# A change to a kernel

A Trainium2 kernel in raw Bass. Each change is traced through the code before it is run; then its result is given, and at the end why.

## The inputs

From the reference program:

~~~python
kernel_name = 'mk_conv_preact_d4_conv_nchw256_e988b3'
~~~

The reference program's inputs, by name, type and shape:

~~~text
x: float32 [4, 256, 64, 64]
L0_conv_conv_w: float32 [256, 256]
L0_conv_bn1_g: float32 [256]
L0_conv_bn1_b: float32 [256]
L0_conv_bn1_m: float32 [256]
L0_conv_bn1_v: float32 [256]
L0_conv_dw_w: float32 [256, 1, 3, 3]
L0_conv_dw_b: float32 [256]
L0_conv_dwbn_g: float32 [256]
L0_conv_dwbn_b: float32 [256]
L0_conv_dwbn_m: float32 [256]
L0_conv_dwbn_v: float32 [256]
L0_conv_off_w: float32 [72, 256]
L0_conv_off_b: float32 [72]
L0_conv_mask_w: float32 [36, 256]
L0_conv_mask_b: float32 [36]
L0_conv_inproj_w: float32 [256, 256]
L0_conv_inproj_b: float32 [256]
L0_conv_outproj_w: float32 [256, 256]
L0_conv_outproj_b: float32 [256]
L0_conv_bn2_g: float32 [256]
L0_conv_bn2_b: float32 [256]
L0_conv_bn2_m: float32 [256]
L0_conv_bn2_v: float32 [256]
L0_conv_se_down_w: float32 [64, 256]
L0_conv_se_down_b: float32 [64]
L0_conv_se_up_w: float32 [256, 64]
L0_conv_se_up_b: float32 [256]
L0_conv_fc1_w: float32 [1024, 256]
L0_conv_fc1_b: float32 [1024]
L0_conv_fc2_w: float32 [256, 1024]
L0_conv_fc2_b: float32 [256]
L1_conv_base_kernel: float32 [8, 32, 32, 3, 3]
L1_conv_ap_w1: float32 [64, 256]
L1_conv_ap_b1: float32 [64]
L1_conv_ap_w2: float32 [8, 64]
L1_conv_ap_b2: float32 [8]
L1_conv_meta_w1: float32 [64, 256]
L1_conv_meta_b1: float32 [64]
L1_conv_meta_w2: float32 [256, 64]
L1_conv_meta_b2: float32 [256]
L2_conv_w_qkv: float32 [1536, 256]
L2_conv_w_out: float32 [256, 512]
L2_conv_b_out: float32 [256]
L2_conv_gamma: float32 [256]
L2_conv_beta: float32 [256]
L3_conv_w_hw: float32 [64, 4, 3, 3]
L3_conv_b_hw: float32 [64]
L3_conv_s_hw: float32 []
L3_conv_w_w: float32 [64, 4, 1, 11]
L3_conv_b_w: float32 [64]
L3_conv_s_w: float32 []
L3_conv_w_h: float32 [64, 4, 11, 1]
L3_conv_b_h: float32 [64]
L3_conv_s_h: float32 []
~~~

## The kernel

This version passes the check below. Parts that the changes do not touch are left out, as marked.

~~~python
from contextlib import ExitStack
import concourse.bass as bass
from concourse import mybir
ALU = mybir.AluOpType
ACT = mybir.ActivationFunctionType
AX_X = mybir.AxisListType.X
F32 = mybir.dt.float32
F16 = mybir.dt.float16
U32 = mybir.dt.uint32
B, C, H, W = 4, 256, 64, 64
P = 128
KC = C // P
HW = H * W
CHUNK = 512
ROWS = CHUNK // W
CHUNKS = HW // CHUNK
PAIRS = CHUNKS // 2
SUBS = CHUNK // P
TILES = HW // P
G, K2 = 4, 9
GC = C // G
PTS = G * K2
CORNERS = 4
# ... lines 24 to 31 left out
MAGIC = 12582912.0
TAB_ROWS = W + HW
TAB_STORES = 2
YPITCH = W + 2
YPLANE = (H + 2) * YPITCH
SETS, SC = 4, 64
HALFP = HW // 2
L3_STEPS = 4
PAIR_ROWS = H // 2 // L3_STEPS
PH_PITCH, PH_SIZE = W, (H // 2 + 5) * W
PW_PITCH, PW_SIZE = W + 5, (H // 2) * (W + 5) + 16
PX_PITCH, PX_SIZE = W + 1, (H // 2 + 1) * (W + 1) + 8
IMG2 = 9 * 1024
L3_TAPS_H = [(d, 0) for d in range(-2, 4)]
L3_TAPS_W = [(0, dx) for dx in range(-5, 6)]
L3_TAPS_X = [(d, dx) for d in (0, 1) for dx in (-1, 0, 1)]
# ... lines 48 to 53 stand in the diff
        ("bn2_g", 2), ("bn2_b", 2), ("bn2_m", 2), ("bn2_v", 2),
        ("outproj_b", 2), ("fc1_b", 8), ("fc2_b", 2), ("se_down_b", 1), ("se_up_b", 2),
        ("ap_b1", 1), ("ap_b2", 2), ("meta_b1", 1), ("meta_b2", 2),
        ("b_out", 2), ("gamma", 2), ("beta", 2), ("l3_b", 4), ("l3_s", 3),
        ("inproj_row", 256), ("om_row", 3 * PTS), ("ident", P), ("gavg", P), ("gavg2", P), ("dw_taps", K2), ("tap_x", K2), ("tap_y", K2), ("tap_nx", K2),
        ("gx_base", PTS), ("gy_base", TILES * K2), ("g_base", PTS)]
# ... lines 60 to 64 left out
A_CONV, A_INP, A_OM, A_DW = 0, 512, 1024, 1024 + 2 * 3 * PTS
# ... lines 66 to 75 left out
R_SIZE = R_ME2 + C
# ... lines 77 to 81 left out
class Own:
    def __init__(self, eng, sem):
        self.eng, self.sem, self.n, self.at, self.k = eng, sem, 0, 0, 0
    def enter(self, it, per):
        self.at, self.per, self.k = it * per, per, 0
    def leave(self, times):
        assert self.k == self.per, (self.k, self.per)
        self.n += self.per * times
        self.at, self.k = 0, 0
    def link(self, ins):
        self.k += 1
        ins.then_inc(self.sem, 1)
        self.eng.wait_ge(self.sem, self.at + (self.n + self.k))
    def settle(self):
        self.n, self.k = self.n + self.k, 0
def network_kernel(nc, x, par, wa, wr, wf, wq, w3, out):
    ctx = ExitStack()
    with ctx:
# ... lines 100 to 104 left out
        def sem(name):
            if name not in sems:
                sems[name] = ctx.enter_context(nc.semaphore(name))
            return sems[name]
# ... lines 109 to 120 left out
        idx = sb("idx", [P, 2, TILES * PTS], U32)
        idx_stage = sb("idx_stage", [P, 2, 2 * PTS], U32)
        wt = sb("wt", [P, TILES * PTS * CORNERS])
        dbuf = sb("dbuf", [P, 4, C])
        img1 = sb("img1", [P, KC * HW])
        img2 = sb("img2", [P, IMG2])
        cb = sb("cb", [P, 4 * 1024])
# ... lines 128 to 130 left out
        PS = ctx.enter_context(nc.psum_tensor("PS", [P, 8, 512], F32))
        def v(name, k=None, rows=P):
            a, w = COL[name]
            return params[0:rows, a:a + w] if k is None else params[0:rows, a + k:a + k + 1]
# ... lines 135 to 141 left out
        eps_c, one_c, neg_one = small(1), small(1), small(1)
        bnv, bninv, bnsh = small(6), small(6), small(6)
        cb1 = small(2)
        rsum, xmean, s_hid, s_z, s_e, s_g, s_ga, s_gc = (small(2) for _ in range(8))
# ... lines 146 to 151 left out
        kmax, cmax, knew, kneg, kdif, kalpha, ksum, esum = (small(KH) for _ in range(8))
        qmax, qsum = small(32), small(32)
        pooled = small(2)
        o_mv, o_sd, o_rs = small(4), small(2), small(1)
        e_mv, e_ms, e_gm = small(8), small(8), small(8)
        e_sq, e_var, e_sd, e_s, e_t, e_s1 = (small(SETS) for _ in range(6))
# ... lines 158 to 167 stand in the diff
        def chunk_of(t, k, c):
            return seg(t, c * CHUNK + k * HW, CHUNK)
        def padded(k, c, dy, dx):
            return seg(img2, c * (ROWS * YPITCH) + (k * YPLANE + dy * YPITCH + dx), ROWS * YPITCH)\
                .rearrange("p (r x) -> p r x", x=YPITCH)[:, :, 0:W]
        x3 = [ring[:].rearrange("p g c -> p (g c)")[:, 0:KC * HW], img1[:]]
        SIZES = (PH_SIZE, PW_SIZE, PX_SIZE)
        FIRST = [sum(SIZES[:f]) for f in range(4)]
        padf = [img2[:, FIRST[f]:FIRST[f + 1]] for f in range(3)]
        hold = [[wb_sb[:, FIRST[f]:FIRST[f + 1]] for f in range(3)],
                [wt[:, FIRST[f]:FIRST[f + 1]] for f in range(2)] + [img2[:, FIRST[3]:FIRST[3] + PX_SIZE]]]
# ... lines 179 to 184 left out
        obuf = [cb[:, j * HALFP:(j + 1) * HALFP] for j in range(2)] \
            + [idx[:].rearrange("p j n -> p (j n)")[:, 0:HALFP].bitcast(F32)]
        PAD_FORM = ((PH_PITCH, 2, 0), (PW_PITCH, 0, 5), (PX_PITCH, 0, 1))
        def pair_rows(s, j, form, part, d, dx):
            pitch, top, left = PAD_FORM[form]
            return seg(pads[j][form][part], s * (PAIR_ROWS * pitch) + ((top + d) * pitch + left + dx), PAIR_ROWS * pitch)\
                .rearrange("p (r x) -> p r x", x=pitch)[:, :, 0:W]
        def interior(form, late=0):
            pitch, top, left = PAD_FORM[form]
            at = (top + late) * pitch + left
            return padf[form][:, at:at + H // 2 * pitch].rearrange("p (r x) -> p r x", x=pitch)[:, :, 0:W]
        def by_parity(ap):
            return ap.rearrange("p (two r x) -> p two r x", two=2, x=W)
        def from_rows(ap):
            return ap.rearrange("p (r two x) -> p two r x", two=2, x=W)
# ... lines 200 to 205 left out
        def done(eng, name, n):
            eng.wait_ge(sem(name), n + (START + 1))
# ... lines 208 to 212 left out
        store_sems = [f"{name}{h}" for name in ("y_stored", "t_stored", "o_stored") for h in range(2)] \
# ... lines 214 to 216 left out
        class Barrier:
            def __init__(self, eng, me):
                self.eng, self.me, self.n = eng, me, 0
            def __call__(self):
                self.n += 1
                if self.me == "sp":
                    self.eng.sem_inc(sem("sp_phase"), 1)
# ... lines 224 to 234 left out
        class Stream:
# ... lines 236 to 252 left out
            def extra(self, gi, after=None):
                t = self.taken.get(gi, 0)
                for g in range(G):
                    self.unit(gi, t, g, 0)
                if after:
                    after(gi, t, 1)
                self.taken[gi] = t + 1
            def rest(self, eng, gi, after=None):
                first = self.taken.get(gi, 0)
                if first < TILES:
                    with eng.Fori(0, TILES - first) as i:
                        for g in range(G):
                            self.unit(gi, i + first, g, 0)
                        if after:
                            after(gi, i + first, 1)
                self.taken[gi] = TILES
        @block.gpsimd
        def _(pool):
            def unit(b, t, g, stage, at):
                pool.wait_ge(sem("ring_free"), t * G + (b * TILES * G + g + 1))
                pool.sem_inc(sem("unit_begun"), 1)
                for p in range(K2):
                    nc.gpsimd.indirect_dma_start(
                        out=ring[:, g, p * CORNERS * GC:(p + 1) * CORNERS * GC], out_offset=None,
                        in_=tab[b], in_offset=bass.IndirectOffsetOnAxis(
                            ap=idx_stage[:, stage, at + g * K2 + p:at + g * K2 + p + 1], axis=0),
                    ).then_inc(sem(f"gathered{g}"), 16)
            def quad(b, i, last):
                for stage in range(2):
                    pool.wait_ge(sem("idx_staged"), i * 2 + (b * TILES // 2 + stage + 1))
                    for h in range(2):
                        t = i * 4 + (2 * stage + h)
                        for g in range(G):
                            if h == 1 and g == G - 1 and not (last and stage == 1):
                                pool.wait_ge(sem("ring_free"), t * G + (b * TILES * G + g + 1))
                                nc.gpsimd.tensor_copy(idx_stage[:, 1 - stage, :], seg(idx[:, b % 2, :], t * PTS + PTS, 2 * PTS))\
# ... lines 289 to 298 stand in the diff
            for name in two_deep:
                sp.sem_inc(sem(name), START)
            for name in ("cS", "cQT"):
                sp.sem_inc(sem(name), 1)
            sp.sem_inc(sem("ring_free"), G)
            barrier = Barrier(sp, "sp")
            loads = {"wa": 0, "wb": 0}
            def store_sums(b, first, n):
                for j in range(n):
                    t = first + j
                    sp.wait_ge(sem("ring_free"), t * G + ((b * TILES + 1) * G + G))
                    sp.dma_start(d_dram[b][bass.ds(t, 1)].rearrange("a p c -> (a p) c"), dbuf[:, j, :])\
                        .then_inc(sem("d_stored"), 16)
            stream = Stream(lambda *u: None)
            def load_indices(b):
                sp.dma_start(idx[:, b % 2, :], idx_dram[b]).then_inc(sem("idx_loaded"), 16)
            def load_weights(b):
                sp.dma_start(wt[:], w_dram[b]).then_inc(sem("wt_loaded"), 16)
# ... lines 317 to 319 left out
            def chunks(part, gi, body, last_body=None, sums_first=False):
                def turn(i, run, streaming=True):
                    if not sums_first:
                        run(i)
                    if gi is not None and streaming:
                        store_sums(gi, i * TURNS[part] + stream.taken.get(gi, 0), TURNS[part])
                    if sums_first:
                        run(i)
                turns = PAIRS - 1 if last_body else PAIRS
                with sp.Fori(0, turns) as i:
                    turn(i, body)
                if last_body:
                    turn(turns, last_body, part != "L2b")
                stream.ended(part, gi, turns if part == "L2b" else PAIRS)
            def A(b, gi):
                if b == 0:
                    sp.dma_start(params[:], par).then_inc(sem("par_loaded"), 16)
                for k in range(KC):
                    sp.dma_start(img1[:, k * HW:(k + 1) * HW], x_img[b][:, k, :]).then_inc(sem(f"x_loaded{k}"), 16)
                load_pack("wa", wa_sb, wa)
# ... lines 340 to 346 stand in the diff
                    pieces = [(t, first, slot) for t in tab for slot in range(2) for first in (slot * HW, slot * HW + W // 2)]
                    for (t, first, slot), name in zip(pieces, store_sems + ["pads_stored"] * (len(pieces) - len(store_sems))):
                        sp.dma_start(t.rearrange("(g r) (s c) -> s r g c", g=G, s=2)[slot][first:first + W // 2],
                                     dbuf[0:W // 2, 0, 0:GC].unsqueeze(1).to_broadcast([W // 2, G, GC])).then_inc(sem(name), 16)
                    for name in store_sems:
                        sp.wait_ge(sem(name), 16)
                    sp.wait_ge(sem("pads_stored"), 16 * (len(pieces) - len(store_sems)))
                barrier()
                def body(i):
                    for h in range(2):
                        n, c = i * 2 + (b * CHUNKS + h), i * 2 + h
                        done(sp, "aY", n)
# ... lines 359 to 361 left out
                    for h in range(2):
                        n, c = i * 2 + (b * CHUNKS + h), i * 2 + h
                        done(sp, "aXE", n)
                        rows_at = tab[b].rearrange("(g r) c -> r g c", g=G)
                        for slot in range(2):
                            sp.dma_start(rows_at[bass.ds(c * CHUNK + (1 - slot) * W, CHUNK)][:, :, slot * GC:(slot + 1) * GC]
                                         .rearrange("(p s) g c -> p s g c", s=SUBS),
# ... lines 369 to 384 stand in the diff
                if b == 1:
                    load_indices(b)
                if gi is not None:
                    stream.extra(gi, store_sums)
                barrier()
            def F(b, gi):
# ... lines 391 to 403 left out
                def f1_last(i):
                    sp.wait_ge(sem("d_stored"), 16 * B * TILES + 16)
                    f1(i)
                if b < B - 1:
                    chunks("F1", gi, f1)
                else:
                    assert stream.taken[gi] == TILES - PAIRS
                    sp.wait_ge(sem("d_stored"), 16 * (B * TILES - PAIRS) + 16)
                    chunks("F1", gi, f1, f1_last, sums_first=True)
# ... lines 413 to 432 left out
            def L2(b, gi):
# ... lines 434 to 468 left out
                for h in range(2):
                    sp.wait_ge(sem(f"o_stored{h}"), 64 * PAIRS * (b + 1) + 16)
# ... lines 471 to 482 left out
            def L3():
# ... lines 484 to 492 left out
                def store(b, q, first, n):
                    for par in range(2):
                        dst = out[b][q * SC:(q + 1) * SC].rearrange("c (r two) x -> two c r x", two=2)[par]
                        src = x3[b % 2][par * SC:(par + 1) * SC, q * HALFP + first * W:q * HALFP + (first + n) * W]
                        sp.dma_start(dst[:, first:first + n, :], rows(src)).then_inc(sem(f"out_stored{q}"), 16)
# ... lines 498 to 521 left out
            for phase, b, gi in plan:
                if phase == "REST":
# ... lines 524 to 526 left out
                    sp.wait_ge(sem("d_stored"), 16 * TILES * (gi + 1) + 16)
# ... lines 528 to 537 left out
        def _(pe):
# ... lines 539 to 549 left out
            def loop(body):
                with pe.Fori(0, PAIRS) as i:
                    body(i)
            def A(b):
# ... lines 554 to 593 left out
                def a2(i, last_pair=False):
                    for h in range(2):
                        n, c = i * 2 + (b * CHUNKS + h), i * 2 + h
                        if not last_pair:
                            done(pe, "dZ", n)
                            depthwise(c + 2, h)
                        done(pe, "dT", n)
                        room(pe, "dE", n)
                        for s in range(SUBS):
                            for k in range(KC):
                                last = mm(PS[:, 4 + h, s * 3 * PTS:(s + 1) * 3 * PTS],
                                          ych[h][:, k * CHUNK + s * P:k * CHUNK + (s + 1) * P],
                                          om[:, k * 3 * PTS:(k + 1) * 3 * PTS], k == 0, k == KC - 1)
                        last.then_inc(sem("dO"), 1)
# ... lines 608 to 614 left out
            def F(b):
# ... lines 616 to 654 left out
                def f2(i):
                    for h in range(2):
                        n, c = i * 2 + (b * CHUNKS + h), i * 2 + h
                        def up(q):
                            room(pe, "gZ", n * 4 + q)
                            for j in range(2):
                                for k in range(KC):
                                    at = k * 4 * C + (2 * q + j) * P
# ... lines 663 to 665 left out
                        def down(q):
# ... lines 667 to 670 left out
                            for j in range(2):
                                for oc in range(KC):
                                    at = (2 * q + j) * C + oc * P
# ... lines 674 to 686 left out
            def L1(b):
# ... lines 688 to 702 left out
                def l1(i):
                    for h in range(2):
                        n, c = i * 2 + (b * CHUNKS + h), i * 2 + h
                        room(pe, "lX", n)
                        for k in range(KC):
                            for tap in range(K2):
                                at = R_SIZE + (k * K2 + tap) * P
# ... lines 710 to 714 left out
            def L2(b):
# ... lines 716 to 733 left out
                def la(i, last_pair=False):
                    for h in range(2):
# ... lines 736 to 780 left out
                        for half in range(2):
                            if not final:
                                pe.wait_ge(sem("cE"), n * 2 + (3 + half))
# ... lines 784 to 823 left out
            def L3():
# ... lines 825 to 828 left out
                def convolve(b, half, form):
# ... lines 830 to 832 left out
                    with pe.Fori(0, 2) as i:
                        if b or half:
                            pe.wait_ge(sem("eX"), i + (b * 12 + half * 6 + form * 2 - 5))
# ... lines 836 to 859 left out
        def _(act):
            barrier = Barrier(act, "act")
            count = {"gn": 0}
            def A_(o, i, f, **kw):
                return nc.scalar.activation(o, i, f, **kw)
            def loop(func, body):
                nc.scalar.preload_act_table(func)
                with act.Fori(0, PAIRS) as i:
                    body(i)
            def deviation():
                count["gn"] += 1
                act.wait_ge(sem("gn_var"), count["gn"])
                A_(gsd, gvar, ACT.Sqrt, bias=eps_c).then_inc(sem("gn_sd"), 1)
            def A(b):
                if b == 0:
                    act.wait_ge(sem("bn_var"), 1)
                    A_(bnv, bnv, ACT.Sqrt, bias=eps_c).then_inc(sem("bn_sd"), 1)
                deviation()
                barrier()
                def a1(i):
                    for h in range(2):
                        n = i * 2 + (b * CHUNKS + h)
                        m = i + b * PAIRS
                        done(act, "aC", n)
# ... lines 884 to 886 left out
                        for oc in range(KC):
                            last = A_(ych[h][:, oc * CHUNK:(oc + 1) * CHUNK], PS[:, 2 * h + oc, :], ACT.Identity,
                                      bias=cb1[:, oc:oc + 1], scale=bninv[:, oc:oc + 1])
                        last.then_inc(sem("aZ"), 1)
                    for h in range(2):
                        n, c = i * 2 + (b * CHUNKS + h), i * 2 + h
                        done(act, "aY", n)
# ... lines 894 to 896 left out
                loop(ACT.Identity, a1)
                barrier()
                for h in range(2):
                    act.wait_ge(sem(f"y_stored{h}"), 16 * KC * PAIRS * (b + 1) + 16)
                def a2(i):
                    for h in range(2):
                        n = i * 2 + (b * CHUNKS + h)
                        done(act, "dD", n)
                        room(act, "dO", n)
                        A_(ych[h][:, 0:CHUNK], PS[:, 2 * h, :], ACT.Identity, bias=bnsh[:, 2:3], scale=bninv[:, 2:3])
# ... lines 907 to 927 stand in the diff
                    for h in range(2):
                        n = i * 2 + (b * CHUNKS + h)
                        done(act, "fT", n)
                        room(act, "fO", n)
                        A_(i2[4 + h], PS[:, 2 * h:2 * h + 2, :].rearrange("p k n -> p (k n)"), ACT.Copy)\
                            .then_inc(sem("fC"), 1)
                    for h in range(2):
                        n, c = i * 2 + (b * CHUNKS + h), i * 2 + h
                        done(act, "fR", n)
                        for k in range(KC):
                            A_(chunk_of(img1, k, c), chunk_of(img1, k, c), ACT.Identity,
                               accum_out=seg(rsums, c + k * CHUNKS, 1))
                loop(ACT.Identity, f1)
                barrier()
                act.wait_ge(sem("se_z"), b + 1)
                A_(s_e, s_z, ACT.Exp, scale=-1.0).then_inc(sem("se_exp"), 1)
                barrier()
                def f2(i):
                    for h in range(2):
                        n = i * 2 + (b * CHUNKS + h)
                        for q in range(4):
                            done(act, "gH", n * 4 + q)
                            room(act, "gB", n * 4 + q)
                            for j in range(2):
                                last = A_(i2[4 + q % 2][:, j * CHUNK:(j + 1) * CHUNK], PS[:, 2 * (q % 2) + j, :], ACT.Identity,
                                          bias=fb[:, 2 * q + j:2 * q + j + 1])
                            last.then_inc(sem("gZ"), 1)
                loop(ACT.Identity, f2)
                barrier()
            def L1(b):
# ... lines 958 to 960 left out
                A_(mz, mz, ACT.Exp, scale=-1.0).then_inc(sem("l1_tanh"), 1)
# ... lines 962 to 976 left out
            def L2(b):
# ... lines 978 to 980 left out
                def normalised(c, h):
                    for k in range(KC):
                        last = A_(i2[h][:, k * CHUNK:(k + 1) * CHUNK], chunk_of(img1, k, c), ACT.Identity,
                                  bias=gn_t[:, k:k + 1], scale=gn_s[:, k:k + 1])
                    last.then_inc(sem("cXN"), 1)
                def exponentials(n):
                    act.wait_ge(sem("cS"), n + 1)
                    for half in range(2):
                        act.wait_ge(sem("cM"), n * 2 + (1 + half))
# ... lines 990 to 994 left out
                def la(i, last_pair=False):
                    for h in range(2):
                        n, c = i * 2 + (b * CHUNKS + h), i * 2 + h
                        act.wait_ge(sem("cX"), n + 1)
                        A_(cb[:, 0:SUBS * C], PS[:, 0:2, :].rearrange("p a n -> p (a n)"), ACT.Copy).then_inc(sem("cXT"), 1)
                        for s in range(SUBS):
# ... lines 1001 to 1003 left out
                            if s < 2:
                                act.wait_ge(sem("cQs"), n * 2 + (1 + s))
                                A_(QS[:, s * 1024:(s + 1) * 1024], QS[:, s * 1024:(s + 1) * 1024], ACT.Exp).then_inc(sem("cQe"), 1)
# ... lines 1007 to 1011 left out
                        for half in range(2):
                            act.wait_ge(sem("cQT"), n * 2 + (2 + half))
# ... lines 1014 to 1042 left out
            def L3():
                act.wait_ge(sem("o_var"), 1)
                A_(o_sd, o_mv.rearrange("p (k s) -> p s k", s=2)[:, 1, :], ACT.Sqrt, bias=eps_c).then_inc(sem("o_sd_ready"), 1)
                act.wait_ge(sem("o_bn_biased"), 1)
                def scaled(b):
                    for q in range(SETS):
                        m = b * SETS + q
                        act.wait_ge(sem(f"e_o{m % OBUFS}"), 16 * (m // OBUFS + 1))
                        at = q % 2 * KC + q // 2
                        A_(obuf[m % OBUFS], obuf[m % OBUFS], ACT.Identity, bias=obn4[:, SETS + at:SETS + at + 1], scale=obn4[:, at:at + 1])\
                            .then_inc(sem("eB"), 1)
                def normalised(b):
                    act.wait_ge(sem("e_var_ready"), b + 1)
                    A_(e_sd, e_var, ACT.Sqrt, bias=eps_c).then_inc(sem("e_sd_ready"), 1)
# ... lines 1057 to 1086 left out
        def _(dve):
            vec = nc.vector
            barrier = Barrier(dve, "dve")
            own = Own(dve, sem("dve_own"))
# ... lines 1091 to 1095 left out
            def unit(b, t, g, j):
                dve.wait_ge(sem(f"gathered{g}"), t * (16 * K2) + 16 * K2 * (b * TILES + 1))
                n = K2 * CORNERS // PARTS
                for part in range(PARTS):
                    rg = ring[:, g, part * n * GC:(part + 1) * n * GC].rearrange("p (k c) -> p k c", c=GC)
                    weights = seg(wt, t * (PTS * CORNERS) + (g * PARTS + part) * n, n)
                    last = vec.tensor_tensor(rg, rg, weights.unsqueeze(2).to_broadcast([P, n, GC]), ALU.mult)
                last.then_inc(sem("weighted"), 1)
                dve.wait_ge(sem("weighted"), t * G + (b * TILES * G + g + 1))
                if g == 0:
                    dve.wait_ge(sem("d_stored"), t * 16 + (16 * b * TILES + 16 - 16 * j))
                vec.tensor_reduce(dbuf[:, j, g * GC:(g + 1) * GC], ring[:, g, :].rearrange("p (k c) -> p c k", c=GC),
                                  AX_X, ALU.add).then_inc(sem("ring_free"), 1)
            stream = Stream(unit)
            def chunks(part, gi, per, body, last_body=None, sums_first=False):
                if gi is not None:
                    dve.wait_ge(sem("wt_loaded"), 16 * (gi + 1))
                turns = PAIRS - 1 if last_body else PAIRS
                own.settle()
                with dve.Fori(0, turns) as i:
                    own.enter(i, per)
                    stream.begin(part, gi, i)
                    if sums_first:
                        stream.finish()
                    body(i)
                    stream.finish()
                own.leave(turns)
                if last_body:
                    stream.begin(part, None if part == "L2b" else gi, turns)
                    last_body(turns)
                    stream.finish()
                stream.ended(part, gi, turns if part == "L2b" else PAIRS)
# ... lines 1128 to 1157 left out
            def clear_borders():
                for k in range(KC):
                    pl = img2[:, k * YPLANE:(k + 1) * YPLANE]
# ... lines 1161 to 1163 left out
            def setup():
                vec.memset(dbuf[:, 0, :], 0.0).then_inc(sem("zeros"), 1)
                vec.memset(eps_c, EPS)
                vec.memset(one_c, 1.0)
                vec.memset(neg_one, -1.0)
                dve.wait_ge(sem("par_loaded"), 16)
                for j, nm in enumerate(("bn1", "dwbn", "bn2")):
# ... lines 1171 to 1173 left out
                link(vec.reciprocal(bninv, bnv))
                for j, nm in enumerate(("bn1", "dwbn", "bn2")):
                    last = vec.tensor_tensor(bninv[:, 2 * j:2 * j + 2], bninv[:, 2 * j:2 * j + 2], v(nm + "_g"), ALU.mult)
                link(last)
                for j, nm in enumerate(("bn1", "dwbn", "bn2")):
                    last = vec.tensor_tensor(bnsh[:, 2 * j:2 * j + 2], bninv[:, 2 * j:2 * j + 2], v(nm + "_m"), ALU.mult)
                link(last)
                for j, nm in enumerate(("bn1", "dwbn", "bn2")):
                    last = vec.tensor_tensor(bnsh[:, 2 * j:2 * j + 2], v(nm + "_b"), bnsh[:, 2 * j:2 * j + 2], ALU.subtract)
                link(last)
                link(vec.tensor_tensor(gsq[:, 0:2], bninv[:, 2:4], v("dw_b"), ALU.mult))
                link(vec.tensor_tensor(bnsh[:, 2:4], bnsh[:, 2:4], gsq[:, 0:2], ALU.add))
            def A(b, gi):
                if b == 0:
                    setup()
# ... lines 1189 to 1197 stand in the diff
                dve.wait_ge(sem("a_bias"), b + 1)
                link(vec.tensor_tensor(cb1, PS[:, 6, 0:2], bninv[:, 0:2], ALU.mult))
                vec.tensor_tensor(cb1, cb1, bnsh[:, 0:2], ALU.add)
                for k in range(KC):
                    w_ = wa_sb[:, A_CONV + k * C:A_CONV + (k + 1) * C]
                    last = vec.tensor_scalar(w_, w_, gn_s[:, k:k + 1], None, ALU.mult)
                link(last)
                barrier()
                def a1(i):
                    for h in range(2):
                        n = i * 2 + (b * CHUNKS + h)
                        stream.give(1, 4)
                        done(dve, "aZ", n)
                        leaky(ych[h], ych[h]).then_inc(sem("aY"), 1)
                    for h in range(2):
                        n, m = i * 2 + (b * CHUNKS + h), i + b * PAIRS
                        done(dve, "aX", n)
                        dve.wait_ge(sem(f"t_stored{h}"), m * (16 * TAB_STORES) + 16)
                        vec.tensor_tensor(xpt[h].rearrange("p (s c) -> p s c", s=SUBS),
                                          PS[:, 4 + 2 * h:6 + 2 * h, :].rearrange("p a (s c) -> p (a s) c", s=2),
                                          v("inproj_row").unsqueeze(1).to_broadcast([P, SUBS, C]), ALU.add)\
                            .then_inc(sem("aXE"), 1)
                chunks("A1", gi, 0, a1)
                barrier()
                OM = img1[:, 0:TILES * 3 * PTS]
                def depthwise(i, streaming=True):
                    for tap in range(K2):
                        w_ = v("dw_taps", tap)
                        for h in range(2):
                            acc, src = rows(dwacc[h]), padded(1, i * 2 + h, tap // 3, tap % 3)
# ... lines 1228 to 1233 left out
                        if streaming and tap % 4 == 3:
                            stream.give(1, 16)
                    last.then_inc(sem("dW"), 1)
                def a2(i, last_pair=False):
                    for h in range(2):
                        n = i * 2 + (b * CHUNKS + h)
                        done(dve, "dZ", n)
                        leaky(ych[h], ych[h]).then_inc(sem("dT"), 1)
                        stream.give(1, 16)
                    if not last_pair:
                        depthwise(i + 1)
                    for h in range(2):
                        n, c = i * 2 + (b * CHUNKS + h), i * 2 + h
                        done(dve, "dO", n)
                        vec.tensor_tensor(seg(OM, c * (SUBS * 3 * PTS), SUBS * 3 * PTS).rearrange("p (s c) -> p s c", s=SUBS),
# ... lines 1249 to 1316 stand in the diff
                    for h in range(2):
                        n, m, c = i * 2 + (b * CHUNKS + h), i + b * PAIRS, i * 2 + h
                        stream.give(1, 4)
                        done(dve, "fO", n)
                        dve.wait_ge(sem(f"fY{h}"), m * 16 + 16)
                        for oc in range(KC):
                            last = vec.scalar_tensor_tensor(out=chunk_of(img1, oc, c), in0=PS[:, 4 + 2 * h + oc, :],
# ... lines 1324 to 1327 left out
                        stream.give(1, 4)
                chunks("F1", gi, 0, f1, sums_first=b == B - 1)
# ... lines 1330 to 1332 left out
                link(vec.tensor_reduce(rsum, rsums.rearrange("p (k c) -> p k c", k=KC), AX_X, ALU.add))
# ... lines 1334 to 1343 left out
                link(vec.reciprocal(s_g, s_g))
# ... lines 1345 to 1455 left out
            def L2(b, gi):
# ... lines 1457 to 1466 left out
                def maximum(n):
                    for half in range(2):
                        s2 = slice(2 * half, 2 * half + 2)
                        dve.wait_ge(sem("cK"), n * 2 + (1 + half))
# ... lines 1471 to 1474 left out
                        dve.wait_ge(sem("cM"), n * 2 + (1 + half))
                        last = vec.tensor_copy(kmax[:, s2], knew[:, s2])
                    link(last)
                def la(i, last_pair=False):
                    for h in range(2):
                        n = i * 2 + (b * CHUNKS + h)
                        for half in range(2):
                            q3 = PS[:, 2 - 2 * half:4 - 2 * half, :].rearrange("p s (a d) -> p (s a) d", d=DH)
                            mx = qmax[:, half * 16:(half + 1) * 16]
                            dve.wait_ge(sem("cQ"), n * 2 + (1 + half))
                            link(vec.tensor_reduce(mx, q3, AX_X, ALU.max))
                            dve.wait_ge(sem("cQT"), n * 2 + 1)
                            vec.tensor_tensor(QS[:, half * 1024:(half + 1) * 1024].rearrange("p (a d) -> p a d", d=DH), q3,
                                              mx.unsqueeze(2).to_broadcast([P, 16, DH]), ALU.subtract).then_inc(sem("cQs"), 1)
# ... lines 1489 to 1493 left out
                        vec.tensor_tensor(qs3, qs3, qsum.unsqueeze(2).to_broadcast([P, 32, DH]), ALU.mult).then_inc(sem("cQn"), 1)
# ... lines 1495 to 1535 left out
            def quantise():
                loaded("wa")
                at = 0
# ... lines 1539 to 1546 left out
            def L3():
# ... lines 1548 to 1556 left out
                vec.tensor_tensor(o_sh, v("beta"), o_sh, ALU.subtract).then_inc(sem("o_bn_ready"), 1)
                vec.memset(img2[:, 0:FIRST[3]], 0.0).then_inc(sem("e_cleared"), 1)
                bias = v("l3_b")
                dve.wait_ge(sem("o_bn_moved"), 64)
                shift = obn4[:, SETS:].rearrange("p (j k) -> p j k", j=2)
                vec.tensor_tensor(shift, shift, bias.rearrange("p (k j) -> p j k", j=2), ALU.add).then_inc(sem("o_bn_biased"), 1)
# ... lines 1563 to 1595 left out
                def finish(b, half, form):
                    for i in range(2):
                        k = b * 12 + half * 6 + form * 2 + i
                        dve.wait_ge(sem("eC"), k + 1)
                        at = (form + 1) * HALFP + (half * 2 + i) * CHUNK
# ... lines 1601 to 1729 left out
~~~

## The check

Each version is built for the chip and then run in the instruction-level simulator with its race detector on. The run must end, and the outputs must be finite and agree with the reference within bounds. A version can fail by a data race, a semaphore race, a deadlock, NaN or inf, wrong values, a read of memory that it has not written, or a refusal by the build. The simulator fills memory that was never written with NaN and refuses most reads of bytes that still belong to an earlier tile.

## Change 1, to the kernel above

~~~diff
--- before.py
+++ after.py
@@ -48,6 +48,7 @@
 L3_TAPS = len(L3_TAPS_H) + len(L3_TAPS_W) + len(L3_TAPS_X)
 START = 2
 OBUFS = 3
+HALF = TILES // 2
 PARTS = 4
 VECS = [("bn1_g", 2), ("bn1_b", 2), ("bn1_m", 2), ("bn1_v", 2),
         ("dwbn_g", 2), ("dwbn_b", 2), ("dwbn_m", 2), ("dwbn_v", 2), ("dw_b", 2),
@@ -158,10 +159,22 @@
         o_bn = small(2 * KC)
         obn4 = small(2 * SETS)
         assert used[0] <= 496, used[0]
+        def count_of(b, half):
+            return 1 + half if b == 0 else b + 2
+        def terms(b, half):
+            if b == 0:
+                n = HALF * PTS
+                slots = [img1[:, TILES * 3 * PTS + j * n:TILES * 3 * PTS + (j + 1) * n] for j in range(8)]
+                at = TILES * 3 * PTS + 8 * n
+                return slots, [img1[:, at + j * HALF * G:at + (j + 1) * HALF * G] for j in range(2)]
+            n = TILES * PTS
+            return [img1[:, 3456 + j * n:3456 + (j + 1) * n] for j in range(4)] \
+                + [img2[:, 4608 + j * n:4608 + (j + 1) * n] for j in range(4)], \
+                [cb[:, j * TILES * G:(j + 1) * TILES * G] for j in range(2)]
         coef = cb[:, 0:KC * K2 * K2]
         ych = [cb[:, h * 1024:(h + 1) * 1024] for h in range(2)]
         xpt = [cb[:, (2 + h) * 1024:(3 + h) * 1024] for h in range(2)]
-        dwacc = [img1[:, TILES * 3 * PTS + h * CHUNK:TILES * 3 * PTS + (h + 1) * CHUNK] for h in range(2)]
+        dwacc = [PS[:, 2 * h + 1, :] for h in range(2)]
         i2 = [img2[:, j * 1024:(j + 1) * 1024] for j in range(9)]
         def seg(t, start, n):
             return t[:, bass.ds(start, n)]
@@ -289,10 +302,21 @@
                                     .then_inc(sem("idx_staged"), 1)
                             unit(b, t, g, stage, h * PTS)
             for b in range(B):
-                pool.wait_ge(sem("idx_loaded"), 16 * (b + 1))
+                if b == 0:
+                    for h in range(2):
+                        pool.wait_ge(sem(f"t_stored{h}"), 16 * TAB_STORES * PAIRS + 16)
+                    pool.wait_ge(sem("idx_made"), 1)
+                else:
+                    pool.wait_ge(sem("idx_loaded"), 16 * (b + 1))
                 nc.gpsimd.tensor_copy(idx_stage[:, 0, :], idx[:, b % 2, 0:2 * PTS]).then_inc(sem("idx_staged"), 1)
-                with pool.Fori(0, TILES // 4 - 1) as i:
-                    quad(b, i, False)
+                first = 0
+                if b == 0:
+                    first = HALF // 4 - 1
+                    with pool.Fori(0, first) as i:
+                        quad(b, i, False)
+                    pool.wait_ge(sem("idx_loaded"), 16)
+                with pool.Fori(0, TILES // 4 - 1 - first) as i:
+                    quad(b, i + first, False)
                 quad(b, TILES // 4 - 1, True)
         @block.sync
         def _(sp):
@@ -340,7 +364,7 @@
                 if b == B - 1:
                     load_pack("wb", wb_sb, wf)
                 if gi is not None:
-                    for _ in range(1 if b == B - 1 else 2):
+                    for _ in range(B - 1 - b):
                         stream.extra(gi, store_sums)
                 if b == 0:
                     sp.wait_ge(sem("zeros"), 1)
@@ -369,16 +393,20 @@
                                          xpt[h].rearrange("p (s g c) -> p s g c", s=SUBS, g=G)).then_inc(sem(f"t_stored{h}"), 16)
                 chunks("A1", gi, body)
                 barrier()
-                chunks("A2", gi, lambda i: None)
+                if gi is not None:
+                    chunks("A2", gi, lambda i: None)
                 for h in range(2):
                     sp.wait_ge(sem(f"y_stored{h}"), 16 * KC * PAIRS * (b + 1) + 16)
                     sp.wait_ge(sem(f"t_stored{h}"), 16 * TAB_STORES * PAIRS * (b + 1) + 16)
-                barrier()
                 if b == 0:
+                    for _ in range(2):
+                        stream.extra(0, store_sums)
+                    barrier()
                     barrier()
                     return
-                sp.wait_ge(sem("idx_made"), b + 1)
-                sp.wait_ge(sem("w_made"), b + 1)
+                barrier()
+                sp.wait_ge(sem("idx_made"), count_of(b, 1))
+                sp.wait_ge(sem("w_made"), count_of(b, 1))
                 sp.dma_start(w_dram[b], img2[:, 0:TILES * PTS * CORNERS]).then_inc(sem("w_stored"), 16)
                 sp.dma_start(idx_dram[b], img1[:, 0:TILES * PTS].bitcast(U32)).then_inc(sem("w_stored"), 16)
                 sp.wait_ge(sem("w_stored"), 32 * b)
@@ -907,21 +935,33 @@
                         act.wait_ge(sem("dW"), i + (b * PAIRS + 1))
                         A_(ych[h][:, CHUNK:], dwacc[h], ACT.Identity, bias=bnsh[:, 3:4], scale=bninv[:, 3:4])\
                             .then_inc(sem("dZ"), 1)
-                loop(ACT.Identity, a2)
-                barrier()
-                T = lambda j: img1[:, 3456 + j * 1152:3456 + (j + 1) * 1152] if j < 4 else \
-                    img2[:, 4608 + (j - 4) * 1152:4608 + (j - 3) * 1152]
-                act.wait_ge(sem("dx_dy"), b + 1)
-                A_(T(2), T(0), ACT.Abs, bias=neg_one)
-                A_(T(3), T(1), ACT.Abs, bias=neg_one)
-                A_(T(0), T(0), ACT.Abs)
-                A_(T(1), T(1), ACT.Abs).then_inc(sem("act_own"), 1)
-                act.wait_ge(sem("act_own"), b * 1 + 1)
-                for j in (0, 1, 2, 3):
-                    last = A_(T(j), T(j), ACT.Relu, bias=one_c, scale=-1.0)
-                last.then_inc(sem("hats"), 1)
-                act.wait_ge(sem("logit_less"), b + 1)
-                A_(T(6), T(6), ACT.Exp).then_inc(sem("mask_exp"), 1)
+                def hats(half):
+                    t_, _ = terms(b, half)
+                    nth = count_of(b, half)
+                    act.wait_ge(sem("dx_dy"), nth)
+                    A_(t_[2], t_[0], ACT.Abs, bias=neg_one)
+                    A_(t_[3], t_[1], ACT.Abs, bias=neg_one)
+                    A_(t_[0], t_[0], ACT.Abs)
+                    A_(t_[1], t_[1], ACT.Abs).then_inc(sem("act_own"), 1)
+                    act.wait_ge(sem("act_own"), nth)
+                    for j in (0, 1, 2, 3):
+                        last = A_(t_[j], t_[j], ACT.Relu, bias=one_c, scale=-1.0)
+                    last.then_inc(sem("hats"), 1)
+                    act.wait_ge(sem("logit_less"), nth)
+                    A_(t_[6], t_[6], ACT.Exp).then_inc(sem("mask_exp"), 1)
+                if b == 0:
+                    nc.scalar.preload_act_table(ACT.Identity)
+                    with act.Fori(0, PAIRS // 2) as i:
+                        a2(i)
+                    hats(0)
+                    for i in range(PAIRS // 2, PAIRS):
+                        a2(i)
+                    hats(1)
+                    barrier()
+                else:
+                    loop(ACT.Identity, a2)
+                    barrier()
+                    hats(1)
                 barrier()
             def F(b):
                 def f1(i):
@@ -1189,9 +1229,10 @@
                 clear_borders()
                 if gi is not None:
                     dve.wait_ge(sem("wt_loaded"), 16 * (gi + 1))
-                    stream.extra(gi)
+                    if b < B - 1:
+                        stream.extra(gi)
                 image_stats(b)
-                if gi is not None and b < B - 1:
+                if b == 1:
                     stream.extra(gi)
                 moments_from(stats)
                 loaded("wa")
@@ -1249,68 +1290,89 @@
                                           PS[:, 4 + h, 0:SUBS * 3 * PTS].rearrange("p (s c) -> p s c", s=SUBS),
                                           v("om_row").unsqueeze(1).to_broadcast([P, SUBS, 3 * PTS]), ALU.add)\
                             .then_inc(sem("dE"), 1)
+                OM3 = OM.rearrange("p (t c) -> p t c", c=3 * PTS)
+                def index(half):
+                    t0, n = (half * HALF, HALF) if b == 0 else (0, TILES)
+                    t_, (top, scale) = terms(b, half)
+                    nth = count_of(b, half)
+                    ox, oy, ml = (OM3[:, t0:t0 + n, j * PTS:(j + 1) * PTS] for j in range(3))
+                    tp = lambda a: a.rearrange("p (t c) -> p t c", c=PTS)
+                    t4 = lambda a: a.rearrange("p (t g k) -> p t g k", g=G, k=K2)
+                    g3 = lambda a: a.rearrange("p (t g) -> p t g", g=G)
+                    part = slice(t0 * PTS, (t0 + n) * PTS)
+                    def less_maximum():
+                        ml4 = ml.rearrange("p t (g k) -> p t g k", k=K2)
+                        link(vec.tensor_reduce(g3(top), ml4, AX_X, ALU.max))
+                        vec.tensor_tensor(t4(t_[6]), ml4, g3(top).unsqueeze(3).to_broadcast([P, n, G, K2]), ALU.subtract)\
+                            .then_inc(sem("logit_less"), 1)
+                    if b:
+                        less_maximum()
+                    else:
+                        done(dve, "dE", (half + 1) * (CHUNKS // 2) - 1)
+                    vec.tensor_tensor(tp(t_[0]), ox, v("gx_base").unsqueeze(1).to_broadcast([P, n, PTS]), ALU.add)
+                    link(vec.tensor_tensor(t4(t_[1]), oy.rearrange("p t (g k) -> p t g k", k=K2),
+                                           v("gy_base").rearrange("p (t k) -> p t k", k=K2)[:, t0:t0 + n, :].unsqueeze(2)
+                                           .to_broadcast([P, n, G, K2]), ALU.add))
+                    for a, t in ((0, 4), (1, 5)):
+                        last = vec.tensor_scalar(t_[t], t_[a], 0.0, float(W - 2), ALU.max, ALU.min)
+                    link(last)
+                    for t in (4, 5):
+                        last = vec.tensor_scalar(t_[t], t_[t], -0.5, MAGIC, ALU.add, ALU.add)
+                    link(last)
+                    for t in (4, 5):
+                        last = vec.tensor_scalar(t_[t], t_[t], -MAGIC, None, ALU.add)
+                    link(last)
+                    for a, t in ((0, 4), (1, 5)):
+                        last = vec.tensor_tensor(t_[a], t_[a], t_[t], ALU.subtract)
+                    last.then_inc(sem("dx_dy"), 1)
+                    link(vec.scalar_tensor_tensor(out=t_[7], in0=t_[5], scalar=float(W), in1=t_[4], op0=ALU.mult, op1=ALU.add))
+                    made = idx[:, 0, part] if b == 0 else img1[:, 0:TILES * PTS].bitcast(U32)
+                    vec.tensor_tensor(tp(made), tp(t_[7]), v("g_base").unsqueeze(1).to_broadcast([P, n, PTS]), ALU.add)\
+                        .then_inc(sem("idx_made"), 1)
+                    if b == 0:
+                        if half == 1:
+                            dve.wait_ge(sem("idx_made"), 2)
+                            dve.sem_inc(sem("idx_loaded"), 16)
+                        less_maximum()
+                    if gi is not None or half == 1:
+                        stream.extra(gi or 0)
+                    dve.wait_ge(sem("mask_exp"), nth)
+                    link(vec.tensor_reduce(g3(top), t4(t_[6]), AX_X, ALU.add))
+                    link(vec.reciprocal(scale, top))
+                    link(vec.tensor_tensor(t4(t_[6]), t4(t_[6]), g3(scale).unsqueeze(3).to_broadcast([P, n, G, K2]), ALU.mult))
+                    dve.wait_ge(sem("hats"), nth)
+                    vec.tensor_tensor(t_[4], t_[1], t_[6], ALU.mult)
+                    link(vec.tensor_tensor(t_[5], t_[3], t_[6], ALU.mult))
+                    Wt = (wt[:, t0 * PTS * CORNERS:(t0 + n) * PTS * CORNERS] if b == 0 else img2[:, 0:4608])\
+                        .rearrange("p (n j) -> p j n", j=CORNERS)
+                    for j, (my, wx) in enumerate(((4, 0), (5, 0), (4, 2), (5, 2))):
+                        last = vec.tensor_tensor(Wt[:, j, :], t_[my], t_[wx], ALU.mult)
+                    last.then_inc(sem("w_made"), 1)
+                    if b == 0:
+                        dve.wait_ge(sem("w_made"), nth)
                 depthwise(0, False)
+                if b == 0:
+                    own.settle()
+                    with dve.Fori(0, PAIRS // 2) as i:
+                        own.enter(i, K2 - 1)
+                        a2(i)
+                    own.leave(PAIRS // 2)
+                    index(0)
+                    a2(PAIRS // 2)
+                    stream.unit(0, 0, 0, 0)
+                    a2(PAIRS // 2 + 1, True)
+                    for g in range(1, G):
+                        stream.unit(0, 0, g, 0)
+                    stream.taken[0] = 1
+                    index(1)
+                    barrier()
+                    dve.sem_inc(sem("wt_loaded"), 16)
+                    barrier()
+                    return
                 chunks("A2", gi, K2 - 1, a2, lambda i: a2(i, True))
                 barrier()
-                T = lambda j: img1[:, 3456 + j * 1152:3456 + (j + 1) * 1152] if j < 4 else \
-                    img2[:, 4608 + (j - 4) * 1152:4608 + (j - 3) * 1152]
-                om3 = OM.rearrange("p (t c) -> p t c", c=3 * PTS)
-                ox, oy, ml = (om3[:, :, j * PTS:(j + 1) * PTS] for j in range(3))
-                tp = lambda a: a.rearrange("p (t c) -> p t c", c=PTS)
-                t9 = lambda a: a.rearrange("p (t k) -> p t k", k=K2)
-                def less_maximum():
-                    link(vec.tensor_reduce(stats8(0), ml4(ml), AX_X, ALU.max))
-                    vec.tensor_tensor(t9(T(6)).rearrange("p (t g) k -> p t g k", g=G), ml4(ml),
-                                      stats8(0).unsqueeze(3).to_broadcast([P, TILES, G, K2]), ALU.subtract)\
-                        .then_inc(sem("logit_less"), 1)
-                if b:
-                    less_maximum()
-                vec.tensor_tensor(tp(T(0)), ox, v("gx_base").unsqueeze(1).to_broadcast([P, TILES, PTS]), ALU.add)
-                link(vec.tensor_tensor(T(1).rearrange("p (t g k) -> p t g k", g=G, k=K2), oy.rearrange("p t (g k) -> p t g k", k=K2),
-                                       v("gy_base").rearrange("p (t k) -> p t k", k=K2).unsqueeze(2).to_broadcast([P, TILES, G, K2]),
-                                       ALU.add))
-                for a, t in ((0, 4), (1, 5)):
-                    last = vec.tensor_scalar(T(t), T(a), 0.0, float(W - 2), ALU.max, ALU.min)
-                link(last)
-                for t in (4, 5):
-                    last = vec.tensor_scalar(T(t), T(t), -0.5, MAGIC, ALU.add, ALU.add)
-                link(last)
-                for t in (4, 5):
-                    last = vec.tensor_scalar(T(t), T(t), -MAGIC, None, ALU.add)
-                link(last)
-                for a, t in ((0, 4), (1, 5)):
-                    last = vec.tensor_tensor(T(a), T(a), T(t), ALU.subtract)
-                last.then_inc(sem("dx_dy"), 1)
-                link(vec.scalar_tensor_tensor(out=T(7), in0=T(5), scalar=float(W), in1=T(4), op0=ALU.mult, op1=ALU.add))
-                made = idx[:, 0, :] if b == 0 else img1[:, 0:TILES * PTS].bitcast(U32)
-                vec.tensor_tensor(tp(made), tp(T(7)), v("g_base").unsqueeze(1).to_broadcast([P, TILES, PTS]), ALU.add)\
-                    .then_inc(sem("idx_made"), 1)
-                if b == 0:
-                    dve.wait_ge(sem("idx_made"), 1)
-                    dve.sem_inc(sem("idx_loaded"), 16)
-                    less_maximum()
-                else:
-                    stream.extra(gi)
-                dve.wait_ge(sem("mask_exp"), b + 1)
-                link(vec.tensor_reduce(stats8(0), T(6).rearrange("p (t g k) -> p t g k", g=G, k=K2), AX_X, ALU.add))
-                link(vec.reciprocal(stats8(1), stats8(0)))
-                link(vec.tensor_tensor(T(6).rearrange("p (t g k) -> p t g k", g=G, k=K2), T(6).rearrange("p (t g k) -> p t g k", g=G, k=K2),
-                                       stats8(1).unsqueeze(3).to_broadcast([P, TILES, G, K2]), ALU.mult))
-                dve.wait_ge(sem("hats"), b + 1)
-                vec.tensor_tensor(T(4), T(1), T(6), ALU.mult)
-                link(vec.tensor_tensor(T(5), T(3), T(6), ALU.mult))
-                Wt = (wt[:] if b == 0 else img2[:, 0:4608]).rearrange("p (n j) -> p j n", j=CORNERS)
-                for j, (my, wx) in enumerate(((4, 0), (5, 0), (4, 2), (5, 2))):
-                    last = vec.tensor_tensor(Wt[:, j, :], T(my), T(wx), ALU.mult)
-                last.then_inc(sem("w_made"), 1)
-                if b == 0:
-                    dve.wait_ge(sem("w_made"), 1)
-                    dve.sem_inc(sem("wt_loaded"), 16)
-                barrier()
-            def stats8(j):
-                return cb[:, j * 128:(j + 1) * 128].rearrange("p (t g) -> p t g", g=G)
-            def ml4(ml):
-                return ml.rearrange("p t (g k) -> p t g k", k=K2)
+                index(1)
+                barrier()
             def F(b, gi):
                 loaded("wb")
                 def f1(i):
~~~

### Trace

1. The hunks in order.
 - `HALF = TILES // 2` = 16.
 - `count_of` and `terms` give semaphore counts and scratch. `dwacc` moves from `img1` to `PS` banks 1 and 3.
 - Pool: image 0 starts on `t_stored*` and `idx_made` ≥ 1, with `idx_loaded` later.
 - SP: extras per A become `B - 1 - b`. Image 0 skips `chunks("A2")` and does two `extra(0, store_sums)`. Waits use `count_of(b, 1)`.
 - ACT: `hats(half)` uses `dx_dy`, `act_own`, `hats`, `logit_less`, `mask_exp`. Image 0's loop is split.
 - DVE: extras in A change; `index(half)` replaces the tail; image 0 has two halves with units of tiles 0 and 1 between them.

2. Constants: HW = 4096, CHUNKS = 8, PAIRS = 4, TILES = 32, PTS = 36. OM is 32*108 = 3456 columns. Image 0 slots are 16*36 = 576 wide, eight of them ending at 3456 + 4608 = 8064. Two sums of 64 end at 8192, which equals `KC * HW`. It fits exactly. The old `dwacc` at 3456 would overlap slot 0, but it has left `img1`.

3. Is a bank shared by two engines? ACT reads `PS[:, 2 * h, :]`, banks 0 and 2, for PE's half. `dwacc` is banks 1 and 3. OM output uses banks 4 and 5. DVE writes banks 1 and 3 for pair i+1 only after `done(dve, "dZ", n)` for both h, and `dZ` hangs on ACT's activation that reads `dwacc[h]`. ACT reads after `dW` ≥ i+1. A1's reads of banks 1 and 3 by ACT precede the barrier before `depthwise(0, False)`. The output is fp32, which the Trainium skill allows for a VectorE write to PSUM, and the tap source is `img2` in SBUF, so one PSUM tensor input at most. The exact tap lines and PE's bank lines are left out; the printed lines show no clash.

4. Does DVE's own count survive the split? `depthwise(0)` makes 8 links and `settle` absorbs them. Trip i waits at i*8 + n + k, k = 1..8. `leave(2)` adds 16 and zeroes `at`. Later links in `index(0)` and `a2(2)` continue from n. `a2(3, True)` has no depthwise and no links. The counts agree.

5. ACT against DVE on image 0. ACT: a2(0), a2(1), hats(0), a2(2), a2(3), hats(1). DVE: a2(0), a2(1), index(0), a2(2), unit, a2(3), three more units, index(1). ACT's a2(2) needs `dW` ≥ 3; DVE made depthwise(2) in trip 1, ahead of `index(0)`. DVE's `mask_exp` ≥ 1 comes from hats(0), which needs `dx_dy` 1 and `logit_less` 1; `less_maximum` for image 0 is issued before the `mask_exp` wait. No cycle. The `dE` wait for half 0 is 3 + 3 = 6, which is START 2 plus chunks 0..3; for half 1 it is 10.

6. Counts: `dx_dy`, `idx_made`, `w_made`, `act_own` rise to 1 and 2 in image 0, then 3, 4, 5. `count_of(1, 1)` = 3 and `count_of(3, 1)` = 5. They match one increment per later image.

7. Can half 1 overwrite scratch still read? Both halves share the slots. DVE enters half 1 after waiting on `mask_exp` 1 and `hats` 1, so ACT has finished half 0. DVE's last reads of slots 2, 4 and 5 are closed by `w_made` ≥ 1 before it issues `dx_dy` 2. During `t_[7]`'s computation DVE reads slots 4 and 5 while ACT writes 0 to 3. Disjoint.

8. Does pool read indices before they exist? The initial copy takes tiles 0,1. Quad i stages tiles 4i+2,3 and 4i+4,5. `first` = 3, so quads 0..2 stage up to tiles 12,13, inside half 0. Quad 3 would stage 16,17; before it stands `idx_loaded` ≥ 16, raised only after `idx_made` ≥ 2. The second loop runs 7 - 3 = 4 trips, quads 3..6, then quad 7. All eight run. DVE's half 1 write is columns 576 on, and pool reads below 504 until the wait.

9. Is the gather table ready? The old route through the later barrier is gone. `t_stored{h}` begins with 16 from the zero pieces and gets 32 per pair: 16 + 128 = 144, equal to `16 * TAB_STORES * PAIRS + 16`. SP waits for 144 as well before it can issue image 1's stores, so no other increment can meet this wait. The zero pieces under `y_stored{h}` were awaited by SP before a barrier which DVE passed, and DVE's `idx_made` carries that to pool.

10. Units of tiles 0 and 1. `stream.unit(0, 0, 0, 0)` waits `gathered0` ≥ 144, nine gathers of 16. It reads `wt` tile 0, made by `index(0)`, which ends with the `w_made` wait. SP's first extra waits `ring_free` ≥ 8: initial 4 plus four groups. It stores `dbuf[:, 0]`. DVE's tile 1 in `index(1)` waits `d_stored` ≥ 32, which fits with a starting 16 (that increment is not printed, but SP's final wait `16 * TILES * (gi + 1) + 16` says so). SP is not at a barrier then: both extras stand before its first barrier. The zero-piece reads of `dbuf` finished before A1. No deadlock.

11. Barriers at the end of A for image 0: SP two, ACT two, DVE two with `sem_inc` between, as before. `wt_loaded` 16 follows `w_made` ≥ 2; image 1 waits for it.

12. Do the stream counts agree between SP and DVE? A(1): SP range(2); DVE one by `b < B - 1`, one by `b == 1`. A(2): one and one. A(3): none and none. The tail extra remains on both for b ≥ 1. Does the assert `stream.taken[gi] == TILES - PAIRS` move? `f1_last` waits on `16 * B * TILES + 16`, all four images, so that gi is 3, which no A streams. The plan and TURNS are left out; `rest` adapts through `taken`.

13. `give` inside image 0's a2 now runs without `stream.begin`. The preceding A1 left the stream at gi None and finished; the body of `give` is left out, and the printed lines show no failure.

14. Later images: `index(1)` follows the barrier, its `cb` sums being at columns 0 to 256 and its slots the same as the old `T(j)`. SP's waits on `idx_made` and `w_made` stay ahead of its DMAs of `img2` and `img1`.

15. Weighing: no printed line leads to a fault. The riskiest new access is pool's early gather from `tab[0]` and staging from `idx`, closed by `t_stored` ≥ 144, `idx_made` ≥ 1 and `idx_loaded` ≥ 16 before quad 3. The remaining doubt is the hidden plan and stream totals. The forecast is a pass.

Verdict before the run: it passes the check (chance of passing: 80 in 100).

### Result

The version passed the check. It also gave the right result on a Trainium2 chip.

## Why change 1 passed

A near version deadlocked:

~~~text
DeadlockException: Deadlock detected!
simulate(): machine quiescent with 8 timeline(s) still parked — deadlock:
  Core 0: DVE waits for ACT, ACT waits for DVE.
  The program has branches, so an instruction said to be still to come may never run.
  Core 0: DVE is stuck at I-18374 (TensorReduce, kernel.py:1339): mask_exp (Sem233) is 1 and must be >= 2. ACT I-15309 (Activation, kernel.py:892) would add 1, but comes 9 instructions after I-15298, where ACT is stuck; 3 more instructions would add to it.
[cut]
~~~

From that version to this one:

~~~diff
--- before.py
+++ after.py
@@ -957,9 +957,10 @@
                     for i in range(PAIRS // 2, PAIRS):
                         a2(i)
+                    hats(1)
                     barrier()
                 else:
                     loop(ACT.Identity, a2)
                     barrier()
-                hats(1)
+                    hats(1)
                 barrier()
             def F(b):
~~~

The fragile place is the order on ACT and DVE for image 0. DVE issues `index(1)` before its barrier, and inside it stops at `dve.wait_ge(sem("mask_exp"), nth)` with `nth` = `count_of(0, 1)` = 2. Only ACT's `hats(1)` can supply the second increment. The passing code calls `hats(1)` ahead of ACT's `barrier()` in the `b == 0` branch; its own needs, `dx_dy` and `logit_less` at 2, are issued by DVE before the `mask_exp` wait.

The near version had one `hats(1)` after the whole `if`/`else`, so for image 0 it followed the barrier. ACT then waited for DVE at the barrier while DVE waited for ACT's Exp. The message fits: `mask_exp` is 1 and must be >= 2 at a TensorReduce, the first reduction after that wait. ACT I-15309 would add 1 but comes 9 instructions after I-15298. That I-15298 is the barrier wait is likely; its kind is not printed. The 3 further increments match `hats(1)` for images 1, 2 and 3.

In those later images DVE runs `index(1)` after its barrier, so `hats(1)` after ACT's barrier is right there. The rule, from the code and confirmed by the message: a producer must not stand behind a barrier that its consumer reaches only after the wait. The chip run was right too.

The trace in hindsight. The forecast was right. Step 5 decided it by listing `hats(1)` straight after ACT's a2(3), but it worked through only `mask_exp` 1. Step 11 counted ACT's two barriers without placing `hats(1)` before the first, which is the point the near version broke.

Step 7 is false in "DVE's last reads of slots 2, 4 and 5": the pairs `(4, 0), (5, 0), (4, 2), (5, 2)` read slots 0, 2, 4 and 5. The `w_made` wait closes all four. Step 1 is inexact in placing the units of tiles 0 and 1 between the halves: only tile 0's stand there, and tile 1's run inside `index(1)` through `stream.extra(gi or 0)`, as step 10 says.

Steps 3, 10, 12 and 13 rested partly on left-out bank lines, the starting `d_stored` increment, the plan and `give`. The passing run settles these doubts for the simulator's check.

To carry over. When a change moves one engine's wait ahead of a barrier for one image only, check that the other engine's matching increment also precedes that barrier in the same branch.
